# A change to a kernel

A Trainium2 kernel in raw Bass. Each change is traced through the code before it is run; then its result is given, and at the end why.

## The inputs

The reference program's inputs, by name, type and shape:

~~~text
x: float32 [64, 32, 256]
cond_2048: float32 [64, 256]
L0_cond_W_ih: float32 [256, 768]
L0_cond_W_hh: float32 [256, 768]
L0_cond_b_ih: float32 [768]
L0_cond_b_hh: float32 [768]
L0_attn_Wq: float32 [2048, 256]
L0_attn_Wk: float32 [2048, 256]
L0_attn_Wv: float32 [2048, 256]
L0_attn_Wo: float32 [256, 2048]
L0_attn_gq: float32 [128]
L0_attn_gk: float32 [128]
L0_cond2_b: float32 [256]
L0_ffn_w_gate: float32 [1024, 256]
L0_ffn_w_up: float32 [1024, 256]
L0_ffn_w_down: float32 [256, 1024]
L0_ffn_ln_weight: float32 [1024]
L1_cond_W_emb: float32 [256, 512]
L1_cond_b_emb: float32 [512]
L1_cond_g_norm: float32 [256]
L1_cond_W_qkv: float32 [256, 768]
L1_cond_g_q: float32 [16]
L1_cond_g_k: float32 [16]
L1_cond_W_out: float32 [256, 256]
L1_attn_gamma: float32 [256]
L1_attn_Wq: float32 [256, 2048]
L1_attn_Wkv: float32 [256, 256]
L1_attn_Wo: float32 [2048, 256]
L1_ffn_w_fc: float32 [1024, 256]
L1_ffn_w_proj: float32 [256, 1024]
~~~

## The kernel

This version passes the check below. Parts that the changes do not touch are left out, as marked.

~~~python
from contextlib import ExitStack
import numpy as np
import concourse.bass as bass
from concourse import mybir
F32 = mybir.dt.float32
BF16 = mybir.dt.bfloat16
I32 = mybir.dt.int32
ALU = mybir.AluOpType
ACT = mybir.ActivationFunctionType
AX = mybir.AxisListType
P = 128
B, T, D = 64, 32, 256
KD = D // P
H, HD = 16, 128
CD = 16
F = 1024
# ... lines 17 to 22 left out
NA = 8
BA = B // NA
TA = BA * T
GA = TA // P
HU = H // 2
# ... lines 28 to 34 left out
NBLK = 2 * F * D // BLK // P
# ... lines 36 to 49 left out
class Tally:
    def __init__(self, sem, per_trip):
        self.sem, self.per_trip, self.n = sem, per_trip, 0
# ... lines 53 to 58 left out
    def end_trip(self):
        assert self.n == self.per_trip, (self.sem, self.n, self.per_trip)
        self.n = 0
def layers(nc, io, out):
    with ExitStack() as ctx:
# ... lines 64 to 80 left out
        w_big = sb("w_big", [P, 4, KD * H * HD])
        gru_mem = sb("gru_mem", [P, H * CT])
        work = sb("work", [P, 13312])
        probs_t = sb("probs_t", [P, H, P])
        x_res = sb("x_res", [P, G, D])
# ... lines 86 to 91 left out
        fc_t = ffn_mem[:, 0:2 * F].rearrange("p (k n) -> p k n", k=KD)
# ... lines 93 to 96 left out
        psum = ctx.enter_context(nc.psum_tensor("psum", [P, 8, 512], F32))
        def bank(b):
            return psum[:, b, :]
# ... lines 100 to 112 left out
        w_ih = carve(gru_mem, KD * 3 * D).rearrange("p (k n) -> p k n", k=KD)
        w_hh = carve(gru_mem, KD * 3 * D).rearrange("p (k n) -> p k n", k=KD)
# ... lines 115 to 119 left out
        bias_rows = x_res[0:2].rearrange("p g d -> p (g d)")[:, 0:3 * D]
        bias_pick = stats[0:2, 0:3 * P].rearrange("p (j n) -> p j n", j=3)
        cand = probs_t[:, 0, :].rearrange("p (m b) -> p m b", m=2)
        w_emb = sb("w_emb", [P, KD * 2 * D])
        raw = gru_mem[:, 4096:6144], gru_mem[:, 6144:8192], work[:, 10752:12800]
        abs_sums = stats[:, 440:443]
        w5 = work[:, 0:NBLK * BLK]
        w5_tmp = work[:, 4096:4096 + 3 * 6 * PC].rearrange("p (u j n) -> p u j n", u=3, j=6)
# ... lines 128 to 141 left out
        hc = work[:, 0:512].rearrange("p (k n) -> p k n", k=KD)
        qk_raw = work[:, 512:4608].rearrange("p (g s n) -> p g s n", g=GA, s=2)
        v_tok = work[:, 4608:6656].rearrange("p (g n) -> p g n", g=GA)
        qk_t = work[:, 6656:8704].rearrange("p (u s h n) -> p u s h n", u=2, s=2, h=HT)
        sq = work[:, 8704:9728].rearrange("p (u n) -> p u n", u=2)
        att = work[:, 10240:10752].rearrange("p (e j) -> p e j", j=T)
        o_t = gru_mem[:, 0:H * TA].rearrange("p (h n) -> p h n", h=H)
# ... lines 149 to 153 left out
        x_t = work[:, 10752:11264].rearrange("p (k n) -> p k n", k=KD)
        y_t = work[:, 11264:11776].rearrange("p (k n) -> p k n", k=KD)
        y_tok = work[:, 11776:12288].rearrange("p (g n) -> p g n", g=GA)
        yq = work[:, 12288:12544].bitcast(BF16)
        yq_t = work[:, 12544:12800].bitcast(BF16).rearrange("p (k n) -> p k n", k=KD)
        sil = work[:, 12800:13312]
# ... lines 160 to 168 left out
        wo1 = w_all[:, 4096:8192].rearrange("p (h n) -> p h n", h=H)
# ... lines 170 to 172 left out
        o1_t = w_all[:, 11520:15616].rearrange("p (h n) -> p h n", h=H)
        y_buf = w_all[:, 15616:16128].rearrange("p (g n) -> p g n", g=GA)
        eye_pad = w_emb[:].rearrange("p (q n) -> p q n", q=4)
        square_junk = w_emb[:, 0:D]
        first_rows = work[:, 9216:9728].rearrange("p (g n) -> p g n", g=GA)
        x_c, x_r = x_in_buf, x1
        xn = work[:, 0:512].rearrange("p (g n) -> p g n", g=GA)
        xn_t = work[:, 512:1024].rearrange("p (k n) -> p k n", k=KD)
        c_qk = work[:, 1024:2048].rearrange("p (g n) -> p g n", g=GA)
        c_sq = work[:, 2048:3072].rearrange("p (g n) -> p g n", g=GA)
        c_pad = work[:, 3072:5120].rearrange("p (g e d) -> p g e d", g=GA, d=T)
        c_v = work[:, 5120:6144].rearrange("p (g h d) -> p g h d", g=GA, h=H)
        c_qk_t = work[:, 6144:7168].rearrange("p (s q n) -> p s q n", s=2, q=4)
        c_o = work[:, 7168:7680].rearrange("p (q n) -> p q n", q=4)
        c_att = work[:, 7680:8704].rearrange("p (g e j) -> p g e j", g=GA, j=T)
        x_ms, x_rms = stats[:, 0:GA], stats[:, 4:4 + GA]
        NC = GA * 2 * H
# ... lines 190 to 193 left out
        xl = work[:, 8704:9216].rearrange("p (g n) -> p g n", g=GA)
        xl_t = work[:, 9216:9728].rearrange("p (k n) -> p k n", k=KD)
        k_rot = work[:, 9728:10240].rearrange("p (s n) -> p s n", s=2)
        v1 = sb("v1", [P, GA, GB, HD])
        p1_t = work[:, 10496:11520].rearrange("p (g n) -> p g n", g=GA)
        r_att = work[:, 11520:12544].rearrange("p (g e j) -> p g e j", g=GA, j=T)
        q_cos = gru_mem[:, 0:4096].rearrange("p (h n) -> p h n", h=H)
        q_sin = gru_mem[:, 4096:8192].rearrange("p (h n) -> p h n", h=H)
        w5_back = gru_mem[:, 0:NBLK * BLK]
        x3_buf = work[:, 12544:13056].rearrange("p (g n) -> p g n", g=GA)
        h2_t = h_all[:, 0, 1:T + 1, :].rearrange("p t b -> p (t b)").rearrange("p (f n) -> p f n", f=KF)
        states = h_all[:, 1, 1:T + 1, :].rearrange("p t b -> p (t b)")
        x3_t = states[:, 0:512].rearrange("p (k n) -> p k n", k=KD)
        y3_t = states[:, 512:1024].rearrange("p (k n) -> p k n", k=KD)
# ... lines 208 to 240 left out
        wb_in, w_out_in, xc_in, xr_in, y_out = (sem(n) for n in ("wb_in", "w_out_in", "xc_in", "xr_in", "y_out"))
# ... lines 242 to 249 left out
        xl_turned, xlt_on, kv_sum, kr_on, v1_on, qh_sum, q_on, sc_sum, s1_on, z1_on, e1_on, p1_on, pv1_sum, o1_on, \
            wo1_sum, x3_on = \
            (tally(n, k) for n, k in (
                ("xl_turned", 1), ("xlt_on", 1), ("kv_sum", 2), ("kr_on", 1), ("v1_on", 1), ("qh_sum", H), ("q_on", H),
                ("sc_sum", GA), ("s1_on", GA), ("z1_on", GA), ("e1_on", GA), ("p1_on", GA), ("pv1_sum", BA),
                ("o1_on", BA), ("wo1_sum", GA), ("x3_on", GA)))
        x3_turned, xt2_on, conv2_on, fc_sum, relu_on, h2_on, pj_sum, y_on = \
            (tally(n, k) for n, k in (
                ("x3_turned", 1), ("xt2_on", 1), ("conv2_on", 2 * T), ("fc_sum", KF), ("relu_on", KF), ("h2_on", KF),
                ("pj_sum", 1), ("y_on", 1)))
        c_step, r_step = tally("c_step", 26), tally("r_step", 11)
# ... lines 261 to 266 stand in the diff
            return 0 if isinstance(c, int) and c == 0 else 6
        def rz(u):
            return psum[:, 2 * u, :].rearrange("p (m s b) -> p m s b", m=4, s=2)
        def nin(u):
            return psum[:, 2 * u + 1, 0:256].rearrange("p (m s b) -> p m s b", m=2, s=2)
        def nhid(u):
            return psum[:, 2 * u + 1, 256:512].rearrange("p (m s b) -> p m s b", m=2, s=2)
        @block.sync
        def _(sp):
# ... lines 276 to 307 left out
            sp.dma_start(x_c, out[:, GA:2 * GA, :]).then_inc(xc_in, 16)
# ... lines 309 to 313 left out
            sp.dma_start(x_r, out[:, 0:GA, :]).then_inc(xr_in, 16)
            def load_c(c):
                sp.wait_ge(xn_on.sem, c)
                sp.dma_start(x_c, out[:, bass.ds(c * GA, GA), :]).then_inc(xc_in, 16)
            def load_r(c):
                sp.wait_ge(x3_on.sem, c * GA)
                sp.dma_start(x_r, out[:, bass.ds(c * GA, GA), :]).then_inc(xr_in, 16)
            def store(c):
                sp.wait_ge(y_on.sem, c + 1)
                sp.dma_start(out[:, bass.ds(c * GA, GA), :], y_buf).then_inc(y_out, 16)
# ... lines 324 to 336 left out
        def _(pe):
# ... lines 338 to 385 left out
            def tile(j, index, parity, g, h0):
                if not (isinstance(index, int) and index < 2):
                    pe.wait_ge(proj_kept.sem, index - 1)
                for k in range(KD):
                    at = k * H * HD + h0 * HD
# ... lines 391 to 449 left out
            def down(c, g):
# ... lines 451 to 454 left out
                for f in range(KF):
                    mm = pe.matmul(bank(7)[:, 0:D], hq_t[:, f, :], down_q[:, f, :], start=(f == 0), stop=(f == KF - 1))
                mm.then_inc(down_sum.sem, 1)
            def turn_x1(c):
                pe.wait_ge(x1_on.sem, GA * c + GA)
                for k in range(KD):
                    for g in range(GA):
                        mm = pe.transpose(bank(7)[:, k * TA + g * P:k * TA + (g + 1) * P],
# ... lines 463 to 471 left out
            def turn_yq(c):
                pe.wait_ge(yq_on.sem, c + 1)
                for k in range(KD):
                    for g in range(GA):
                        mm = pe.transpose(bank_bf(7)[:, k * TA + g * P:k * TA + (g + 1) * P],
                                          yq[:, g * D + k * P:g * D + (k + 1) * P], ident_bf[:])
                mm.then_inc(yq_turned.sem, 1)
            def residual(c, groups):
                for g in groups:
                    for h in range(H):
                        mm = pe.matmul(bank(wo_bank(c) + g)[:, 0:D], o_t[:, h, g * P:(g + 1) * P],
                                       w_big[:, 3, h * D:(h + 1) * D], start=(h == 0), stop=(h == H - 1))
                    mm.then_inc(wo_sum.sem, 1)
            def chunk(i, attend, ffn, more):
                c = i - 1
                first = isinstance(i, int) and i == 0
# ... lines 488 to 493 left out
                if ffn:
                    pe.wait_ge(ot_on.sem, PAIRS * 2 * i)
                    if not (isinstance(c, int) and c == 0):
# ... lines 497 to 581 left out
            def cond_qk(g):
                for k in range(KD):
                    mm = pe.matmul(bank(5), xn_t[:, k, g * P:(g + 1) * P], w_qkv[:, k, 0:2 * D],
                                   start=(k == 0), stop=(k == KD - 1))
                mm.then_inc(cqkv_sum.sem, 1)
            def cond_v():
                for g in range(GA):
                    for k in range(KD):
                        mm = pe.matmul(bank(4)[:, g * D:(g + 1) * D], xn_t[:, k, g * P:(g + 1) * P],
                                       w_qkv[:, k, 2 * D:3 * D], start=(k == 0), stop=(k == KD - 1))
                mm.then_inc(cqkv_sum.sem, 1)
            def cond_turn(c, g):
# ... lines 594 to 596 left out
                for s in range(2):
                    for q in range(4):
                        mm = pe.transpose(bank(4 + s)[:, q * P:(q + 1) * P],
                                          c_pad[:, g, (s * H + 4 * q):(s * H + 4 * q + 4), :], ident[:])
# ... lines 601 to 619 left out
            def cond_project(c, g):
                pe.wait_ge(co_on.sem, GA * c + g + 1)
                for q in range(4):
                    mm = pe.matmul(bank(c_bank(c) + 1)[:, g * D:(g + 1) * D], c_o[:, q, :], w_out[:, q, :], start=(q == 0), stop=(q == 3))
                mm.then_inc(cw_sum.sem, 1)
            def q_heads(c, heads):
                for h in heads:
# ... lines 627 to 630 left out
                    elif h >= 4:
                        pe.wait_ge(q_on.sem, H * c + h - 3)
                    for k in range(KD):
                        mm = pe.matmul(bank((h + 2) % 4)[:, 0:TA], wq1[:, k, h * HD:(h + 1) * HD], xl_t[:, k, :],
                                       start=(k == 0), stop=(k == KD - 1))
                    mm.then_inc(qh_sum.sem, 1)
            def rot_scores(c, g):
                pe.wait_ge(q_on.sem, H * c + H)
# ... lines 639 to 652 left out
            def rot_project(c, g, heads):
                pe.wait_ge(o1_on.sem, BA * c + BA)
                for h in heads:
                    mm = pe.matmul(bank(2 + g)[:, 0:D], o1_t[:, h, g * P:(g + 1) * P], wo1[:, h, :],
                                   start=(h == 0), stop=(h == H - 1), skip_group_check=True)
                if heads[-1] == H - 1:
                    mm.then_inc(wo1_sum.sem, 1)
            def fc(c):
                for f in range(KF):
# ... lines 662 to 668 stand in the diff
                for k in range(KD):
# ... lines 670 to 675 stand in the diff
                    pe.wait_ge(cs_on.sem, 2 * GA * c)
                channels_first(bank(4), xn).then_inc(xn_turned.sem, 1)
            def chunk1(i, cond, rot, ffn, prep):
                ci, ni = i + 1, i - 1
                if rot:
                    pe.wait_ge(xl_on.sem, i + 1)
                    channels_first(bank(0), xl).then_inc(xl_turned.sem, 1)
                if cond:
# ... lines 684 to 692 stand in the diff
                        for k in range(KD):
                            mm = pe.matmul(bank(1)[:, j * TA:(j + 1) * TA], w_kv[:, k, j * HD:(j + 1) * HD], xl_t[:, k, :],
                                           start=(k == 0), stop=(k == KD - 1))
                    mm.then_inc(kv_sum.sem, 1)
                if cond:
                    pe.wait_ge(cqkv_kept.sem, 3 * ci + 1)
                    cond_qk(1)
                if rot:
# ... lines 701 to 706 left out
                if cond:
                    pe.wait_ge(cqkv_kept.sem, 3 * ci + 3)
                    cond_turn(ci, 0)
                if rot:
                    q_heads(i, (10, 11, 12))
                if cond:
                    cond_scores(ci, 0, 0)
                if rot:
                    q_heads(i, (13, 14, 15))
                if cond:
                    cond_scores(ci, 0, 1)
                if rot:
                    rot_scores(i, 0)
                    rot_scores(i, 1)
                if cond:
# ... lines 722 to 724 left out
                if rot:
                    rot_outputs(i, 0)
                    rot_outputs(i, 1)
                if cond:
                    cond_outputs(ci, 0)
                if rot:
                    rot_project(i, 0, range(0, 8))
                if cond:
                    cond_project(ci, 0)
                    cond_outputs(ci, 1)
                if rot:
                    rot_project(i, 0, range(8, H))
# ... lines 737 to 751 stand in the diff
                            mm = pe.matmul(bank(6)[:, g * D:(g + 1) * D], h2_t[:, f, g * P:(g + 1) * P], proj_t[:, f, :],
                                           start=(f == 0), stop=(f == KF - 1))
                    mm.then_inc(pj_sum.sem, 1)
            c = NA - 1
            turn_rows(0)
            pe.wait_ge(wb_in, 16 * 4)
# ... lines 758 to 772 left out
            pe.wait_ge(w_out_on.sem, 1)
            cond_outputs(0, 0)
            pe.wait_ge(yqt_on.sem, c + 1)
            gate_up(c, 0)
            cond_project(0, 0)
            cond_outputs(0, 1)
            gate_up(c, 1)
# ... lines 780 to 791 stand in the diff
            pe.wait_ge(x2_on.sem, NA * GA)
            chunk1(0, True, True, False, True)
            with pe.Fori(0, NA - 3) as last:
                chunk1(last + 1, True, True, True, True)
            chunk1(NA - 2, True, True, True, False)
            chunk1(NA - 1, False, True, True, False)
            chunk1(NA, False, False, True, False)
        @block.scalar
        def _(act):
# ... lines 801 to 803 left out
            def recurrence(quad, first, last):
                for step in range(4):
# ... lines 806 to 831 left out
                    if step == 3 and not last:
                        absolute(quad + 1, last=isinstance(quad, int) and quad == T // 4 - 2)
            def absolute(quad, last=False):
                act.wait_ge(w5_based.sem, quad + 1)
                if not (isinstance(quad, int) and quad == 0):
# ... lines 837 to 839 left out
                if last:
                    ins = act.activation(last_piece, w5[:, quad * PC:(quad + 1) * PC], ACT.Copy)
                ins.then_inc(shr_pre.sem, 1)
            def raised(quad, g, begin, end):
                if begin == 0:
                    if g == 0:
                        act.wait_ge(shr_pre.sem, quad + 1)
                    if not (isinstance(quad, int) and quad == 0):
# ... lines 848 to 851 left out
            def scaled(quad, g, begin, end):
                if begin == 0 and not (isinstance(quad, int) and quad == 0 and g < 2):
                    act.wait_ge(rest_pool.sem, quad * REST + (0, REST_END[0] - REST, REST_END[0])[g])
                for j, n in list(enumerate(GROUPS[g][BY_DVE[g]:]))[begin:end]:
                    act.activation(w5_scaled[g][j], w5_abs, ACT.Copy, scale=float(1.0 / SHRINKS[n]))\
# ... lines 857 to 869 left out
            const_on.raised_by(act.activation(ident_bf[:], ident[:], ACT.Copy))
            def keep_tile(dst, index, parity):
                act.wait_ge(proj_sum.sem, index + 1)
                act.activation(dst, bank(parity), ACT.Copy).then_inc(proj_kept.sem, 1)
# ... lines 874 to 886 left out
            def take_scores(unit, n):
                act.wait_ge(s_sum.sem, unit * PAIRS + n + 1)
                if not (isinstance(unit, int) and unit == 0) and n == 0:
                    act.wait_ge(p_on.sem, unit)
                for b in range(GB):
                    q = slice(b * T, (b + 1) * T)
                    src = bank(4 + n % 2)[q, :].rearrange("p (h j) -> p h j", h=HT)[:, :, b * T:(b + 1) * T]
                    ins = act.activation(att[q, n * HT:(n + 1) * HT, :], src, ACT.Copy)
                ins.then_inc(s_on.sem, 1)
            def keep_turned(unit, n):
# ... lines 897 to 899 left out
                act.activation(qk_t[:, n % 2, 0], bank(2), ACT.Copy)
                act.activation(qk_t[:, n % 2, 1], bank(3), ACT.Copy, scale=cols[:, GK0:GK0 + 1]).then_inc(t_on.sem, 1)
# ... lines 902 to 904 left out
            def keep_outputs(unit, u, tiles):
                for n in tiles:
# ... lines 907 to 909 left out
                    act.activation(o_t[:, h0:h0 + HT, g * P:(g + 1) * P],
                                   bank(4 + n % 2).rearrange("p (h n) -> p h n", h=HT), ACT.Copy).then_inc(ot_on.sem, 1)
# ... lines 912 to 922 left out
            def keep_hidden(c, g):
# ... lines 924 to 926 left out
                act.activation(hq_t.rearrange("p f n -> p (f n)"), bank_bf(6), ACT.Copy).then_inc(hqt_on.sem, 1)
            def keep_x1(c):
                act.wait_ge(x1_turned.sem, c + 1)
                act.activation(x_t.rearrange("p k n -> p (k n)"), bank(7), ACT.Copy).then_inc(xt_on.sem, 1)
            def keep_y(c):
                act.wait_ge(y_turned.sem, c + 1)
                act.activation(y_tok.rearrange("p g n -> p (g n)"), bank(6), ACT.Copy).then_inc(ytok_on.sem, 1)
            def keep_yq(c):
                act.wait_ge(yq_turned.sem, c + 1)
                act.activation(yq_t.rearrange("p k n -> p (k n)"), bank_bf(7)[:, 0:KD * TA], ACT.Copy)\
# ... lines 937 to 946 left out
            def chunk(i, attend, ffn, more):
                c = i - 1
                first = isinstance(i, int) and i == 0
# ... lines 950 to 1027 left out
            def keep_w5(tiles):
                for n in tiles:
                    act.wait_ge(w5_turned.sem, n + 1)
                    src = bank(2 + n % 2).rearrange("p (j n) -> p j n", j=4)
                    if n < 4:
                        dst = fc_t[:, :, 2 * n * P:(2 * n + 2) * P].rearrange("p k (o n) -> p o k n", o=2)
# ... lines 1034 to 1037 left out
                    w5_kept.raised_by(act.activation(dst, src, ACT.Copy))
            def row_squares(c):
                act.wait_ge(xc_in, 16 * c + 16)
                for g in range(GA):
                    if not (isinstance(c, int) and c == 0 and g == 0):
                        act.wait_ge(xs_on.sem, GA * c + g)
                    act.activation(square_junk, rows_of(c)[:, g, :], ACT.Square, accum_out=x_ms[:, g:g + 1]).then_inc(xs_on.sem, 1)
            def keep_cond_qk(c, g, n):
                act.wait_ge(cqkv_sum.sem, 3 * c + n)
                act.activation(c_qk[:, g, :], bank(5), ACT.Copy).then_inc(cqkv_kept.sem, 1)
            def keep_cond_v(c):
                act.wait_ge(cqkv_sum.sem, 3 * c + 2)
                for g in range(GA):
                    ins = act.activation(c_v[:, g, :, 0:CD], bank(4)[:, g * D:(g + 1) * D]
                                         .rearrange("p (h d) -> p h d", d=CD), ACT.Copy)
                ins.then_inc(cqkv_kept.sem, 1)
            def keep_cond_turned(c, g):
                act.wait_ge(cturned.sem, GA * c + g + 1)
                act.activation(c_qk_t[:, 0].rearrange("p q n -> p (q n)"), bank(4), ACT.Copy)
                act.activation(c_qk_t[:, 1].rearrange("p q n -> p (q n)"), bank(5), ACT.Copy).then_inc(ct_on.sem, 1)
            def take_cond_scores(c, g, half):
                act.wait_ge(cs_sum.sem, 2 * GA * c + 2 * g + half + 1)
                if half == 0 and not (isinstance(c, int) and c == 0):
                    act.wait_ge(cp_on.sem, GA * c - GA + g + 1)
                for b in range(GB):
                    q = slice(b * T, (b + 1) * T)
                    src = psum[q, 4:6, :].rearrange("p r (h j) -> p (r h) j", h=4)[:, :, b * T:(b + 1) * T]
                    ins = act.activation(c_att[q, g, 8 * half:8 * half + 8, :], src, ACT.Copy)
# ... lines 1066 to 1069 left out
            def keep_cond_outputs(c, g):
                act.wait_ge(cpv_sum.sem, GA * c + g + 1)
                if not (isinstance(c, int) and c == 0 and g == 0):
                    act.wait_ge(cw_sum.sem, GA * c + g)
                act.activation(c_o.rearrange("p q n -> p (q n)"), bank(c_bank(c)), ACT.Copy).then_inc(co_on.sem, 1)
            def rot_exps(c, g):
                act.wait_ge(z1_on.sem, GA * c + g + 1)
                act.activation(r_att[:, g], r_att[:, g], ACT.Exp).then_inc(e1_on.sem, 1)
            def keep_rot_outputs(c, g):
                if g == 0 and not (isinstance(c, int) and c == 0):
                    act.wait_ge(wo1_sum.sem, GA * c)
                for n in range(g * GB, (g + 1) * GB):
# ... lines 1082 to 1087 stand in the diff
                    if f >= 2:
                        act.wait_ge(h2_on.sem, KF * c + f - 1)
                    act.activation(relu[:, f % 2, :], bank(f % 2)[:, 0:TA], ACT.Relu).then_inc(relu_on.sem, 1)
            def chunk1(i, cond, rot, ffn, prep):
                ci, ni = i + 1, i - 1
                if rot:
                    act.wait_ge(xl_turned.sem, i + 1)
                    for k in range(KD):
                        ins = act.activation(xl_t[:, k, :], bank(0)[:, k * TA:(k + 1) * TA], ACT.Copy,
                                             scale=cols[:, GM0 + k:GM0 + k + 1])
                    ins.then_inc(xlt_on.sem, 1)
# ... lines 1099 to 1107 stand in the diff
                    act.wait_ge(kv_sum.sem, 2 * i + 2)
                    for b in range(GB):
                        q = slice(b * T, (b + 1) * T)
                        ins = act.activation(v1[q, :, b, :], bank(0)[q, 0:GA * HD].rearrange("p (g n) -> p g n", g=GA), ACT.Copy)
                    ins.then_inc(v1_on.sem, 1)
                if cond:
# ... lines 1114 to 1117 left out
                if rot:
                    rot_exps(i, 0)
                if cond:
                    take_cond_scores(ci, 1, 0)
                if rot:
                    rot_exps(i, 1)
                if cond:
                    take_cond_scores(ci, 1, 1)
                    cond_exps(ci, 0)
                if rot:
                    keep_rot_outputs(i, 0)
                    keep_rot_outputs(i, 1)
                if cond:
                    cond_exps(ci, 1)
                    keep_cond_outputs(ci, 0)
# ... lines 1133 to 1138 stand in the diff
            for n in range(QK_TILES):
                keep_qk(0, True, (n,))
                if n >= 2:
                    act.wait_ge(ss_on.sem, n - 1)
                act.wait_ge(proj_kept.sem, n + 1)
                part = qk_raw[:, n // 4, n // 2 % 2, n % 2 * 512:(n % 2 + 1) * 512]
# ... lines 1145 to 1189 left out
        def _(pool):
# ... lines 1191 to 1235 left out
            def times_scale(quad):
                piece = last_piece if isinstance(quad, int) and quad == PIECES - 1 else w5[:, bass.ds(quad * PC, PC)]
# ... lines 1238 to 1247 left out
            def squares(unit, tiles):
                for n in tiles:
                    g, j, half = n // 4, n // 2 % 2, n % 2
                    pool.wait_ge(proj_kept.sem, unit * TILES + n + 1)
                    if not (isinstance(unit, int) and unit == 0 and n < 2):
# ... lines 1253 to 1280 left out
            def norm_rms(c):
                pool.wait_ge(lv_on.sem, c + 1)
                pool.tensor_tensor(l_r, l_ms, minus_half[:, 0:GA], ALU.pow).then_inc(lr_on.sem, 1)
# ... lines 1284 to 1287 left out
            def chunk1(i, cond, rot, ffn, prep):
                if cond:
                    cond_squares(i + 1)
                if cond:
                    norm_rms(i + 1)
# ... lines 1293 to 1298 left out
            chunk(0, True, False, True)
            with pool.Fori(0, NA - 2) as last:
                chunk(last + 1, True, True, True)
            chunk(NA - 1, True, True, False)
            pool.wait_ge(pv_sum.sem, UNITS * PAIRS)
            pads_on.raised_by(pool.memset(c_pad, 0.0))
            pads_on.raised_by(pool.memset(c_v, 0.0))
# ... lines 1306 to 1314 stand in the diff
            chunk1(NA - 2, True, True, True, False)
            chunk1(NA - 1, False, True, True, False)
            chunk1(NA, False, False, True, False)
        @block.vector
        def _(dve):
            def link(ins, step=prep_step, trip=0, fill=None):
                step.raised_by(ins)
# ... lines 1322 to 1324 left out
            def conv(c, lags, x, y, in_on, halves, conv_on, bias):
                for lag in lags:
                    for k in range(KD):
                        tap = taps[:, k, B - 1 - lag:B - lag]
                        src = x[:, k, :].rearrange("p (b t) -> p b t", t=T)
                        dst = y[:, k, :].rearrange("p (b t) -> p b t", t=T)
                        if lag == 0:
                            if k < halves:
                                dve.wait_ge(in_on.sem, c * halves + k + 1)
                            ins = dve.tensor_scalar(dst, src, tap, bias[:, k:k + 1] if bias is not None else None,
                                                    ALU.mult, ALU.add if bias is not None else ALU.bypass)
                        else:
                            dve.wait_ge(conv_on.sem, 2 * T * c + KD * lag + k - 1)
                            ins = dve.scalar_tensor_tensor(dst[:, :, lag:], src[:, :, :T - lag], tap,
                                                           dst[:, :, lag:], ALU.mult, ALU.add)
                        ins.then_inc(conv_on.sem, 1)
            def rsqrt(link_up, y, x, tmp):
                link_up(dve.tensor_scalar(tmp.bitcast(I32), x.bitcast(I32), 1, None, ALU.logical_shift_right))
                link_up(dve.tensor_scalar(y.bitcast(I32), tmp.bitcast(I32), -1.0, float(0x5f3759df), ALU.mult, ALU.add))
                for _ in range(3):
                    link_up(dve.tensor_tensor(tmp, y, y, ALU.mult))
                    link_up(dve.scalar_tensor_tensor(tmp, tmp, -0.5, x, ALU.mult, ALU.mult))
                    link_up(dve.scalar_tensor_tensor(y, tmp, 1.5, y, ALU.add, ALU.mult))
# ... lines 1348 to 1352 left out
            def piece_in(quad):
# ... lines 1354 to 1356 left out
                if not (isinstance(quad, int) and quad == 0):
# ... lines 1358 to 1362 left out
                in_step.end_trip()
            def piece_out(quad):
                def slink(ins):
                    link(ins, out_step, quad)
                piece = last_piece if isinstance(quad, int) and quad == PIECES - 1 else w5[:, bass.ds(quad * PC, PC)]
# ... lines 1368 to 1372 left out
                slink(dve.scalar_tensor_tensor(pick, pick, 2.0, shrinks.unsqueeze(2).broadcast_to([P, NS, PB]),
                                               ALU.mult, ALU.add))
# ... lines 1375 to 1379 left out
                slink(dve.tensor_scalar(piece, piece, MAGIC, MAGIC, ALU.add, ALU.subtract))
                out_step.end_trip()
            def errors(quad, g):
                if not (isinstance(quad, int) and quad == PIECES - 1 and g == 2):
                    dve.wait_ge(sq_pool.sem, 3 * quad + g + 1)
                dve.wait_ge(sq_act.sem, 3 * quad + g + 1)
                dve.tensor_reduce(err[:, GROUPS[g][0]:GROUPS[g][-1] + 1, :].rearrange("p s b -> p (s b)"),
                                  blocks(w5_tmp[:, g, 0:len(GROUPS[g]), :].rearrange("p j n -> p (j n)")),
                                  AX.X, ALU.add).then_inc(shr_err.sem, 1)
            def round_off(quad, g):
# ... lines 1390 to 1393 left out
                last = isinstance(quad, int) and quad == PIECES - 1 and g == 2
                for j, n in enumerate(GROUPS[g][:None if last else BY_DVE[g]]):
                    tmp = w5_tmp[:, g, j, :]
                    ins = dve.scalar_tensor_tensor(tmp, w5_abs, -float(1.0 / SHRINKS[n]), tmp, ALU.mult, ALU.add)
                ins.then_inc(rest_dve.sem, 1)
            def recurrence(quad, first, last):
                for step in range(4):
# ... lines 1401 to 1406 left out
                    dve.scalar_tensor_tensor(cand, gates[:, 0:2], 1.0, nhid(u)[:, :, s, :], ALU.add, ALU.mult)\
                        .then_inc(cand_in.sem, 1)
                    dve.wait_ge(cand_in.sem, 2 * t + 1)
                    dve.scalar_tensor_tensor(cand, cand, 0.5, nin(u)[:, :, s, :], ALU.mult, ALU.add)\
                        .then_inc(cand_in.sem, 1)
                    dve.scalar_tensor_tensor(keep, gates[:, 2:4], 1.0, h_old, ALU.add, ALU.mult).then_inc(carry_on.sem, 1)
                    dve.tensor_scalar(fresh, gates[:, 2:4], -0.5, 0.5, ALU.mult, ALU.add).then_inc(carry_on.sem, 1)
# ... lines 1414 to 1419 left out
                    dve.scalar_tensor_tensor(h_new, keep, 0.5, fresh, ALU.mult, ALU.add).then_inc(h_on.sem, 1)
# ... lines 1421 to 1445 left out
            for m in range(4):
                src = bank(5)[:, m * B:(m + 1) * B]
                if m < KD:
                    link(dve.tensor_scalar(film[:, 0, m, :], src, cols[:, BE0 + m:BE0 + m + 1], 1.0, ALU.add, ALU.add))
                    film_on.raised_by(dve.tensor_scalar(film[:, 0, m, :], film[:, 0, m, :],
                                                        cols[:, GN0 + m:GN0 + m + 1], None, ALU.mult))
                else:
                    film_on.raised_by(dve.tensor_scalar(film[:, 1, m - KD, :], src, cols[:, BE0 + m:BE0 + m + 1], None,
                                                        ALU.add))
# ... lines 1455 to 1458 left out
            def ternary():
                dve.wait_ge(raw_sum_all.sem, 1)
                link(dve.tensor_scalar(cols[:, WM0:WM0 + 3], bank(7)[:, 0:3], 1.0 / (F * D), 1e-5, ALU.mult, ALU.max))
                link(dve.reciprocal(cols[:, WM0 + 3:WM0 + 6], cols[:, WM0:WM0 + 3]))
                for j, dst in enumerate((gate_q, up_q, down_q)):
                    link(dve.tensor_scalar(raw[j], raw[j], cols[:, WM0 + 3 + j:WM0 + 4 + j], MAGIC, ALU.mult, ALU.add))
                    link(dve.tensor_scalar(raw[j], raw[j], MAGIC, 1.0, ALU.subtract, ALU.min))
                    ternary_on.raised_by(dve.tensor_scalar(dst.rearrange("p a b -> p (a b)"), raw[j], -1.0, None, ALU.max))
            def sums(unit, tiles):
                for n in tiles:
# ... lines 1469 to 1471 left out
                    dve.tensor_reduce(qk_ms[:, at:at + HT], sq[:, n % 2, :].rearrange("p (h d) -> p h d", d=HD),
                                      AX.X, ALU.add).then_inc(ss_on.sem, 1)
            def inverse_rms(unit):
# ... lines 1475 to 1477 left out
                nlink(dve.tensor_scalar(qk_ms, qk_ms, 1.0 / HD, 1e-5, ALU.mult, ALU.add))
                rsqrt(nlink, qk_r, qk_ms, qk_tmp)
                norm_step.end_trip()
# ... lines 1481 to 1485 left out
            def soft_in(unit):
# ... lines 1487 to 1492 left out
                ulink(dve.tensor_tensor(att, att, mask.unsqueeze(1).broadcast_to([P, H, T]), ALU.add))
                ulink(dve.tensor_reduce(row_max, att, AX.X, ALU.max))
                dve.tensor_tensor(att, att, per_row(row_max, T), ALU.subtract).then_inc(z_on.sem, 1)
            def soft_out(unit, first):
# ... lines 1497 to 1499 left out
                ulink(dve.tensor_reduce(row_sum, att, AX.X, ALU.add))
                ulink(dve.reciprocal(row_sum, row_sum))
                ulink(dve.tensor_tensor(att, att, per_row(row_sum, T), ALU.mult))
                soft_step.end_trip()
# ... lines 1504 to 1511 left out
            def quantise_y(c, flink):
# ... lines 1513 to 1519 left out
                for g in range(GA):
                    ins = dve.tensor_scalar(y_tok[:, g, :], y_tok[:, g, :], y_scale[:, g:g + 1], MAGIC, ALU.mult, ALU.add)
# ... lines 1522 to 1539 left out
            def quantise_hidden(c, g, flink):
                dve.wait_ge(hss_on.sem, GA * c + g + 1)
                dve.tensor_scalar(h_ms, h_ss, 1.0 / F, 1e-6, ALU.mult, ALU.add).then_inc(hms_on.sem, 1)
# ... lines 1543 to 1549 left out
                flink(dve.tensor_scalar(hid_w, hid_w, h_f, MAGIC, ALU.mult, ALU.add))
# ... lines 1551 to 1553 left out
            def add_ffn(c, g):
                dve.wait_ge(down_sum.sem, GA * c + g + 1)
                dve.scalar_tensor_tensor(x1[:, g, :], bank(7)[:, 0:D], h_as[g], x1[:, g, :], ALU.mult, ALU.add)\
                    .then_inc(x2_on.sem, 1)
            def add_attention(c, g):
                dve.wait_ge(wo_sum.sem, GA * c + g + 1)
                dve.tensor_tensor(x1[:, g, :], bank(wo_bank(c) + g)[:, 0:D], x_in_buf[:, g, :], ALU.add).then_inc(x1_on.sem, 1)
            def chunk(i, attend, ffn, more):
                c = i - 1
                first = isinstance(i, int) and i == 0
# ... lines 1564 to 1578 left out
                if ffn:
                    dve.wait_ge(x_in, 16 * c + 16)
                    if not (isinstance(c, int) and c == 0):
# ... lines 1582 to 1584 left out
                    conv(c, range(T), x_t, y_t, xt_on, 1, conv_on, cols[:, B0:B0 + KD])
# ... lines 1586 to 1608 left out
                if attend and not more:
                    dve.wait_ge(w_out_in, 16 * 2)
                    w_out_on.raised_by(dve.tensor_tensor(w_out, w_out, eye_pad, ALU.add))
# ... lines 1612 to 1618 left out
                if ffn:
                    add_ffn(c, 1)
                    ffn_step.end_trip()
# ... lines 1622 to 1625 left out
            def normalise_rows(c):
                dve.wait_ge(xs_on.sem, GA * c + GA)
                dve.tensor_scalar(x_ms, x_ms, 1.0 / D, 1e-6, ALU.mult, ALU.add).then_inc(xms_on.sem, 1)
# ... lines 1629 to 1632 left out
            def film_rows(c, clink):
# ... lines 1634 to 1636 left out
                for j, op in ((0, ALU.mult), (1, ALU.add)):
                    for k in range(KD):
                        src = bank(4)[:, k * TA:(k + 1) * TA] if j == 0 else xn_t[:, k, :]
                        ins = dve.tensor_tensor(by_sequence(xn_t[:, k, :]), by_sequence(src), of_sequence(j, k), op)
                    if j == 0:
                        clink(ins)
                ins.then_inc(xnt_on.sem, 1)
            def cond_rms(c, clink):
                for g in range(GA):
                    dve.wait_ge(csq_on.sem, GA * c + g + 1)
                    dve.tensor_reduce(c_ms[:, 32 * g:32 * g + 32], c_sq[:, g, :].rearrange("p (e d) -> p e d", d=CD),
                                      AX.X, ALU.add).then_inc(css_on.sem, 1)
                dve.wait_ge(css_on.sem, GA * c + GA)
                clink(dve.tensor_scalar(c_ms, c_ms, 1.0 / CD, 1e-6, ALU.mult, ALU.add))
                rsqrt(clink, c_r, c_ms, c_tmp)
            def cond_norm(c, g, clink):
                part = c_qk[:, g, :].rearrange("p (e d) -> p e d", d=CD)
                clink(dve.tensor_tensor(c_pad[:, g, :, 0:CD], part, per_row(c_r[:, 32 * g:32 * g + 32], CD), ALU.mult))
                dve.tensor_tensor(c_pad[:, g, H:, 0:CD], c_pad[:, g, H:, 0:CD],
                                  gqk_row[:, 0:1, :].broadcast_to([P, H, CD]), ALU.mult).then_inc(cqn_on.sem, 1)
            def cond_soft_in(c, g, clink):
                dve.wait_ge(cs_on.sem, 2 * GA * c + 2 * g + 2)
                clink(dve.tensor_reduce(c_max, c_att[:, g], AX.X, ALU.max))
                dve.tensor_tensor(c_att[:, g], c_att[:, g], per_row(c_max, T), ALU.subtract).then_inc(cz_on.sem, 1)
            def cond_soft_out(c, g, clink):
                dve.wait_ge(ce_on.sem, GA * c + g + 1)
                clink(dve.tensor_reduce(c_sum, c_att[:, g], AX.X, ALU.add))
                clink(dve.reciprocal(c_sum, c_sum))
                clink(dve.tensor_tensor(c_att[:, g], c_att[:, g], per_row(c_sum, T), ALU.mult))
                if isinstance(c, int) and c == 0 and g == 0:
# ... lines 1667 to 1673 left out
            def layer_norm(c, clink):
                dve.wait_ge(cw_sum.sem, GA * c + GA)
                for g in range(GA):
                    ins = dve.bn_stats(l_bn[:, g, :], bank(c_bank(c) + 1)[:, g * D:(g + 1) * D])
                clink(ins)
                dve.tensor_tensor(l_mean, l_bn[:, :, 1], l_bn[:, :, 4], ALU.add)
                dve.tensor_tensor(l_var, l_bn[:, :, 2], l_bn[:, :, 5], ALU.add)
                clink(dve.tensor_tensor(l_d, l_bn[:, :, 1], l_bn[:, :, 4], ALU.subtract))
                dve.tensor_scalar(l_mean, l_mean, 0.5, None, ALU.mult)
                dve.tensor_scalar(l_var, l_var, 1.0 / D, 1e-5, ALU.mult, ALU.add)
                clink(dve.scalar_tensor_tensor(l_d, l_d, 0.25, l_d, ALU.mult, ALU.mult))
                dve.tensor_tensor(l_ms, l_var, l_d, ALU.add).then_inc(lv_on.sem, 1)
                dve.wait_ge(lr_on.sem, c + 1)
                for g in range(GA):
                    ins = dve.tensor_scalar(xl[:, g, :], bank(c_bank(c) + 1)[:, g * D:(g + 1) * D], l_mean[:, g:g + 1], l_r[:, g:g + 1],
                                            ALU.subtract, ALU.mult)
                ins.then_inc(xl_on.sem, 1)
            def turn_k(c, rlink):
                dve.wait_ge(kv_sum.sem, 2 * c + 1)
                for j, tabs in enumerate(((cos_k, sin_k2), (sin_k, cos_k2))):
                    for s in range(2):
                        ins = dve.tensor_tensor(by_sequence((k_rot, k_tmp)[j][:, s, :]),
                                                by_sequence(bank(1)[:, j * TA:(j + 1) * TA]),
                                                of_step(tabs[s], BA), ALU.mult)
                rlink(ins)
                dve.tensor_tensor(k_rot.rearrange("p s n -> p (s n)"), k_rot.rearrange("p s n -> p (s n)"),
                                  k_tmp.rearrange("p s n -> p (s n)"), ALU.add).then_inc(kr_on.sem, 1)
            def turn_q(c, heads):
                for h in heads:
                    dve.wait_ge(qh_sum.sem, H * c + h + 1)
                    src = by_sequence(bank((h + 2) % 4)[:, 0:TA])
# ... lines 1705 to 1708 left out
            def rot_soft_in(c, g, rlink):
                att1 = r_att[:, g]
                dve.wait_ge(sc_sum.sem, GA * c + g + 1)
                if not (isinstance(c, int) and c == 0):
# ... lines 1713 to 1715 left out
                rlink(dve.tensor_tensor(att1, att1, of_step(mask, H), ALU.add))
                rlink(dve.tensor_reduce(r_max, att1, AX.X, ALU.max))
                dve.tensor_tensor(att1, att1, per_row(r_max, T), ALU.subtract).then_inc(z1_on.sem, 1)
            def rot_soft_out(c, g, rlink):
                att1 = r_att[:, g]
                dve.wait_ge(e1_on.sem, GA * c + g + 1)
                rlink(dve.tensor_reduce(r_sum, att1, AX.X, ALU.add))
# ... lines 1723 to 1728 stand in the diff
                    link(ins, c_step, ci)
# ... lines 1730 to 1737 stand in the diff
                        next(heads, None)
                if rot:
                    turn_k(i, rlink)
                    turn_heads(1)
                if cond:
                    cond_rms(ci, lambda ins: link(ins, c_step, ci, heads))
                    cond_norm(ci, 0, clink)
                    turn_heads(1)
                    cond_norm(ci, 1, clink)
# ... lines 1747 to 1750 left out
                turn_heads(H)
                if rot:
# ... lines 1753 to 1755 left out
                if cond:
                    cond_soft_in(ci, 0, clink)
                if rot:
                    rot_soft_out(i, 1, rlink)
                if cond:
                    cond_soft_out(ci, 0, clink)
                    cond_soft_in(ci, 1, clink)
                conv2(range(4, 10))
                if cond:
                    cond_soft_out(ci, 1, clink)
                conv2(range(10, T))
                if cond:
                    layer_norm(ci, clink)
                    c_step.end_trip()
# ... lines 1770 to 1787 stand in the diff
            normalise_k(0)
            errors(PIECES - 1, 2)
            piece_out(PIECES - 1)
            chunk(0, True, False, True)
            with dve.Fori(0, NA - 2) as last:
                chunk(last + 1, True, True, True)
            chunk(NA - 1, True, True, False)
            def clink(ins):
                link(ins, c_step, 0)
            def flink(ins):
                link(ins, ffn_step, NA - 1)
            def conv1(lags):
                conv(NA - 1, lags, x_t, y_t, xt_on, 1, conv_on, cols[:, B0:B0 + KD])
            c = NA - 1
            film_rows(0, clink)
# ... lines 1803 to 1807 left out
            cond_rms(0, clink)
            dve.wait_ge(pads_on.sem, 4)
            cond_norm(0, 0, clink)
            cond_norm(0, 1, clink)
            conv1(range(8, T))
            cond_soft_in(0, 0, clink)
            quantise_y(c, flink)
            cond_soft_out(0, 0, clink)
            cond_soft_in(0, 1, clink)
            cond_soft_out(0, 1, clink)
# ... lines 1818 to 1829 stand in the diff
            ffn_step.end_trip()
            dve.wait_ge(w5_kept.sem, 8)
            chunk1(0, True, True, False, True)
            with dve.Fori(0, NA - 3) as last:
                chunk1(last + 1, True, True, True, True)
            chunk1(NA - 2, True, True, True, False)
            chunk1(NA - 1, False, True, True, False)
# ... lines 1837 to 1846 left out
def host_layouts(inp):
    a = {k: np.asarray(v) for k, v in inp.items()}
    x, cond = a["x"], a["cond_2048"]
# ... lines 1850 to 1857 left out
    def heads_padded(w):
        padded = np.zeros((4, T, 4, D), np.float32)
        padded[:, :CD] = w.reshape(4, 4, CD, D).transpose(1, 2, 0, 3)
        return np.ascontiguousarray(padded.reshape(P, 4, D))
# ... lines 1862 to 1864 left out
    return {
        "x_steps": np.ascontiguousarray(x.reshape(B, T, KD, P).transpose(3, 2, 1, 0)).reshape(P, KD, T * B),
        "x_tok": np.ascontiguousarray(x.reshape(NTRIP * G, P, D).transpose(1, 0, 2)),
        "condT": np.ascontiguousarray(cond.reshape(B, KD, P).transpose(2, 1, 0)),
# ... lines 1869 to 1894 left out
        "eye_pad": heads_padded(np.eye(D, dtype=np.float32)),
    }
def kernel(**inputs):
# ... lines 1898 to 1902 left out
    out = nc.dram_tensor("out", (P, NTRIP * G, D), F32, kind="ExternalOutput").ap()
    layers(nc, io, out)
    got = run_bass_kernel_spmd(nc, [arrays], core_ids=[0]).results[0]["out"]
    return np.ascontiguousarray(got.reshape(P, NTRIP * G, D).transpose(1, 0, 2)).reshape(B, T, D)
~~~

## The check

Each version is built for the chip and then run in the instruction-level simulator with its race detector on. The run must end, and the outputs must be finite and agree with the reference within bounds. A version can fail by a data race, a semaphore race, a deadlock, NaN or inf, wrong values, a read of memory that it has not written, or a refusal by the build. The simulator fills memory that was never written with NaN and refuses most reads of bytes that still belong to an earlier tile.

## Change 1, to the kernel above

~~~diff
--- before.py
+++ after.py
@@ -261,6 +261,10 @@
         block = ctx.enter_context(nc.Block())
         def rows_of(c):
             return first_rows if isinstance(c, int) and c == 0 else x_c
+        def ffn1(c):
+            if isinstance(c, int) and c == NA - 1:
+                return x_c, *(work[:, j * 512:(j + 1) * 512].rearrange("p (k n) -> p k n", k=KD) for j in range(2))
+            return x3_buf, x3_t, y3_t
         def wo_bank(c):
             return 0 if isinstance(c, int) and c == NA - 1 else 6
         def c_bank(c):
@@ -662,7 +666,7 @@
                     if f >= 2:
                         pe.wait_ge(relu_on.sem, KF * c + f - 1)
                     for k in range(KD):
-                        mm = pe.matmul(bank(f % 2)[:, 0:TA], fc_t[:, k, f * P:(f + 1) * P], y3_t[:, k, :],
+                        mm = pe.matmul(bank(f % 2)[:, 0:TA], fc_t[:, k, f * P:(f + 1) * P], ffn1(c)[2][:, k, :],
                                        start=(k == 0), stop=(k == KD - 1))
                     mm.then_inc(fc_sum.sem, 1)
             def channels_first(dst, src):
@@ -670,6 +674,9 @@
                     for g in range(GA):
                         mm = pe.transpose(dst[:, k * TA + g * P:k * TA + (g + 1) * P], src[:, g, k * P:(k + 1) * P], ident[:])
                 return mm
+            def turn_x3(c):
+                pe.wait_ge(x3_on.sem, GA * c + GA)
+                channels_first(bank(7), ffn1(c)[0]).then_inc(x3_turned.sem, 1)
             def turn_rows(c):
                 pe.wait_ge(xn_on.sem, c + 1)
                 if not (isinstance(c, int) and c == 0):
@@ -684,9 +691,8 @@
                     pe.wait_ge(xnt_on.sem, ci + 1)
                     cond_qk(0)
                     cond_v()
-                if ffn:
-                    pe.wait_ge(x3_on.sem, GA * ni + GA)
-                    channels_first(bank(7), x3_buf).then_inc(x3_turned.sem, 1)
+                if ffn and rot:
+                    turn_x3(ni)
                 if rot:
                     pe.wait_ge(xlt_on.sem, i + 1)
                     for j in range(2):
@@ -737,15 +743,19 @@
                 if cond:
                     cond_project(ci, 1)
                 if rot:
-                    rot_project(i, 1, range(0, 10))
+                    rot_project(i, 1, range(0, 10 if cond else H))
+                if rot and not cond:
+                    turn_x3(i)
                 if ffn:
                     pe.wait_ge(conv2_on.sem, 2 * T * ni + 2 * T)
                     fc(ni)
                 if prep:
                     turn_rows(i + 2)
-                if rot:
+                if rot and cond:
                     rot_project(i, 1, range(10, H))
                 if ffn:
+                    if not rot:
+                        pe.wait_ge(y_on.sem, ni)
                     pe.wait_ge(h2_on.sem, KF * ni + KF)
                     for g in range(GA):
                         for f in range(KF):
@@ -780,12 +790,12 @@
             cond_project(0, 1)
             gate_up(c, 2)
             gate_up(c, 3)
-            turn_rows(1)
             pe.wait_ge(w5_again, 16)
             turn_w5(range(0, 2))
             down_turn(c, 0)
             turn_w5(range(2, 4))
             down(c, 0)
+            turn_rows(1)
             down_turn(c, 1)
             down(c, 1)
             turn_w5(range(4, 8))
@@ -1082,6 +1092,9 @@
                     act.wait_ge(pv1_sum.sem, BA * c + n + 1)
                     act.activation(o1_t[:, :, n * T:(n + 1) * T], bank(2 + n % 2).rearrange("p (h i) -> p h i", h=H),
                                    ACT.Copy).then_inc(o1_on.sem, 1)
+            def keep_x3(c):
+                act.wait_ge(x3_turned.sem, c + 1)
+                act.activation(ffn1(c)[1].rearrange("p k n -> p (k n)"), bank(7), ACT.Copy).then_inc(xt2_on.sem, 1)
             def relus(c):
                 for f in range(KF):
                     act.wait_ge(fc_sum.sem, KF * c + f + 1)
@@ -1099,9 +1112,8 @@
                 if cond:
                     keep_cond_qk(ci, 0, 1)
                     keep_cond_v(ci)
-                if ffn:
-                    act.wait_ge(x3_turned.sem, ni + 1)
-                    act.activation(x3_t.rearrange("p k n -> p (k n)"), bank(7), ACT.Copy).then_inc(xt2_on.sem, 1)
+                if ffn and rot:
+                    keep_x3(ni)
                 if cond:
                     keep_cond_qk(ci, 1, 3)
                 if rot:
@@ -1133,6 +1145,8 @@
                     keep_cond_outputs(ci, 1)
                 if prep:
                     row_squares(i + 2)
+                if rot and not cond:
+                    keep_x3(i)
                 if ffn:
                     relus(ni)
             act.wait_ge(shr_err.sem, 3 * PIECES - 1)
@@ -1306,9 +1320,9 @@
             pads_on.raised_by(pool.memset(v1[:], 0.0))
             cond_squares(0)
             hidden_rms(NA - 1, 0)
-            norm_rms(0)
             row_rms(1)
             hidden_rms(NA - 1, 1)
+            norm_rms(0)
             chunk1(0, True, True, False, True)
             with pool.Fori(0, NA - 3) as last:
                 chunk1(last + 1, True, True, True, True)
@@ -1723,6 +1737,12 @@
                 rlink(dve.reciprocal(r_sum, r_sum))
                 rlink(dve.tensor_tensor(att1, att1, per_row(r_sum, T), ALU.mult))
                 dve.transpose(p1_t[:, g, :], att1.rearrange("p e j -> p (e j)")).then_inc(p1_on.sem, 1)
+            def add_attention1(c):
+                dve.wait_ge(xr_in, 16 * c + 16)
+                for g in range(GA):
+                    dve.wait_ge(wo1_sum.sem, GA * c + g + 1)
+                    dve.tensor_tensor(ffn1(c)[0][:, g, :], bank(2 + g)[:, 0:D], x_r[:, g, :], ALU.add)\
+                        .then_inc(x3_on.sem, 1)
             def chunk1(i, cond, rot, ffn, prep):
                 ci, ni = i + 1, i - 1
                 def clink(ins):
@@ -1730,8 +1750,8 @@
                 def rlink(ins):
                     link(ins, r_step, i)
                 def conv2(lags):
-                    if ffn:
-                        conv(ni, lags, x3_t, y3_t, xt2_on, 1, conv2_on, None)
+                    if ffn and rot:
+                        conv(ni, lags, *ffn1(ni)[1:], xt2_on, 1, conv2_on, None)
                 heads = turn_q(i, range(H)) if rot else iter(())
                 def turn_heads(n):
                     for _ in range(2 * n):
@@ -1770,18 +1790,19 @@
                 if prep:
                     normalise_rows(i + 2)
                     film_rows(i + 2, lambda ins: link(ins, c_step, i + 2))
+                if rot and not cond:
+                    add_attention1(i)
+                    conv(i, range(T), *ffn1(i)[1:], xt2_on, 1, conv2_on, None)
                 if ffn:
                     dve.wait_ge(y_out, 16 * ni + 16)
                     dve.wait_ge(pj_sum.sem, ni + 1)
-                    dve.tensor_tensor(y_buf.rearrange("p g n -> p (g n)"), bank(6), x3_buf.rearrange("p g n -> p (g n)"),
-                                      ALU.add).then_inc(y_on.sem, 1)
-                if rot:
-                    dve.wait_ge(xr_in, 16 * i + 16)
+                    dve.tensor_tensor(y_buf.rearrange("p g n -> p (g n)"), bank(6),
+                                      ffn1(ni)[0].rearrange("p g n -> p (g n)"), ALU.add).then_inc(y_on.sem, 1)
+                if rot and cond:
                     if ffn:
                         dve.wait_ge(y_on.sem, ni + 1)
-                    for g in range(GA):
-                        dve.wait_ge(wo1_sum.sem, GA * i + g + 1)
-                        dve.tensor_tensor(x3_buf[:, g, :], bank(2 + g)[:, 0:D], x_r[:, g, :], ALU.add).then_inc(x3_on.sem, 1)
+                    add_attention1(i)
+                if rot:
                     r_step.end_trip()
             sums(0, range(QK_TILES))
             inverse_rms(0)
@@ -1818,12 +1839,12 @@
             hidden(c, 0, (0, 1))
             weigh(c, 0)
             quantise_hidden(c, 0, flink)
-            layer_norm(0, clink)
-            c_step.end_trip()
             hidden(c, 1, (0, 1))
             weigh(c, 1)
             normalise_rows(1)
             quantise_hidden(c, 1, flink)
+            layer_norm(0, clink)
+            c_step.end_trip()
             film_rows(1, lambda ins: link(ins, c_step, 1))
             add_ffn(c, 0)
             add_ffn(c, 1)
~~~

### Trace

1. Hunks in order.
- `ffn1(c)` gives `x_c`, `work[0:512]` and `work[512:1024]` for integer c = 7, otherwise `x3_buf, x3_t, y3_t`.
- `fc` reads `ffn1(c)[2]`. `turn_x3` writes bank 7, waits `x3_on` and raises `x3_turned`.
- PE `chunk1`: `turn_x3(ni)` only with rot. Without cond, all 16 heads of group 1 are projected first, then `turn_x3(i)`. A `y_on` wait is added when rot is off.
- PE prologue: `turn_rows(1)` (bank 4) moves from before `w5_again` to after `down(c, 0)`.
- ACT: `keep_x3` early with ffn and rot, and again before `relus` for rot without cond.
- Pool: `norm_rms(0)` moves after `hidden_rms(NA - 1, 1)`.
- DVE: `add_attention1`, `conv2` only with rot, a whole `conv(i, range(T), ...)` in trip 7, and y before x3 only with cond.
- DVE prologue: `layer_norm(0)` and `c_step.end_trip()` move after `quantise_hidden(c, 1)`.

2. Which trips take which branch? Trip 0 has ffn off. Trips 1 to 5 pass a register value, so `ffn1` falls to `x3_buf`. Trip 6 has ni = 5, also the old buffers. Trip 7 has i = 7 and ni = 6: old buffers for ni, new ones for i. Trip 8 has ni = 7: new buffers. Each view is [P, 2, 256], the old shape. `x_c` is `x_in_buf`, indexed `[:, g, :]` as `x3_buf` is. Three names replace three, and `*ffn1(ni)[1:]` supplies conv's x and y.

3. Counts for trip 7. `x3_on`: chunks 0 to 6 give 14, and `add_attention1(7)` brings 16. `turn_x3(7)` waits 2*7+2 = 16. `x3_turned` goes 7 to 8, and `keep_x3(7)` waits 8. `xt2_on` reaches 8, and conv with c = 7 and halves = 1 waits 8. `conv2_on` goes from 448 to 512. Its lag waits are 448 + 2*lag + k - 1, and `fc(7)` waits 512. In trip 8 `conv2` does nothing, so nothing is raised twice. `fc(6)` waits 448; later increments come from the same engine in queue order, so 448 still means conv(6).

4. Can trip 7 deadlock? DVE `add_attention1(7)` waits `wo1_sum` 15 and 16. PE raises both before `turn_x3(7)`, because `range(0, 10 if cond else H)` ends at 15 and the test `heads[-1] == H - 1` holds. PE then waits for x3, ACT's `keep_x3(7)` follows, and DVE runs conv(7). PE's `fc(6)` needs only 448, already reached, and ACT's `relus(6)` come after `keep_x3(7)`. DVE reaches y(6) after conv(7) and waits `pj_sum` 7, which needs `fc(6)`, relus and h2, none of them behind y(6). The chain ends.

5. Is `x_c` free when `add_attention1(7)` writes it? Its last rows are c = 7, prepared in trip 5 by `row_squares(7)` and `normalise_rows(7)`. DVE waits `xs_on` for ACT's reads, which themselves follow `xc_in`. `turn_rows(7)` waits `xn_on`, and DVE's film of 7 follows that turn. Prep is off in trips 6 and 7. SP's loop lines are left out; no printed line loads `x_c` past row block 7.

6. `work[0:512]` is `xn`, last read by `turn_rows(7)` on PE, before the `turn_x3(7)` that ACT waits for. `work[512:1024]` is `xn_t`, last read by `cond_qk` and `cond_v` of 7 in trip 6. DVE writes y only after `xt2_on` 8, behind `x3_turned` 8, and matmuls complete in program order as the Trainium skill's TensorE page states. Both ranges are written before use: ACT copies all 512 columns, and lag 0 of conv fills y. Printed work views used in trip 7 begin at 8704, so they do not overlap.

7. Bank 7: `turn_x3(7)` overwrites what `keep_x3(6)` read. DVE waited `xt2_on` 7 for conv(6) before raising x3 of 7, so that read is over. The copy into SBUF has ordinary ACT operands, and the adds have one PSUM input each.

8. Bank 6: pj(7) overwrites what y(6) reads. The old path through `x3_on` is gone in trip 8. The added `pe.wait_ge(y_on.sem, ni)` waits 7, which y(6) brings. In trip 7, pj(6) against y(5): `turn_x3(6)` waited 14, and in trip 6 cond is on, so DVE waited `y_on` 6 before x3 of 6. In trip 7, y(6) reads `x3_buf`, still intact since x3 of 7 went to `x_c`.

9. `fc(7)` writes banks 0 and 1 for f = 0, 1 without a relu wait. PE waited `h2_on` 8*6+8 before pj(6), and each h2 follows its relu. That covers ACT's reads of f = 6, 7 if h2 is made from `relu`; its lines are left out but unchanged.

10. Prologue, pool against DVE. DVE order: hidden 0, rows 1, hidden 1, layer norm. Pool order: `hidden_rms(7, 0)`, `row_rms(1)`, `hidden_rms(7, 1)`, `norm_rms(0)`. They match. The c_step count still ends before film of 1, and `normalise_rows` prints no c_step link, so the count of 26 is unchanged.

11. Prologue, PE. Film of 1 on DVE waits for `turn_rows(1)`, now behind `down(c, 0)`. That needs hidden group 0 quantised, which DVE does earlier. `down(c, 1)` may need `add_ffn(c, 0)` to free bank 7; that lies after film of 1, whose turn precedes `down(c, 1)`. No cycle. `layer_norm` reads bank 1 later; the next printed writer of bank 1 is the key matmul in `chunk1(0)`, behind `xl_on` and `xlt_on`. `turn_w5` uses banks 2 and 3, `down_turn` bank 6 and `down` bank 7.

12. What did the moved wait cover? `turn_rows(1)` waits `xn_on` 2, raised after DVE's hidden(c, 1). It used to hold `turn_w5(range(0, 2))` and `down_turn(c, 0)` until all gate and up results were read. Now `down_turn(c, 0)` may write bank 6 once group 0 is quantised, while hidden(c, 1) may still read the output of `gate_up(c, 2)` and `gate_up(c, 3)`. Which banks `gate_up` uses and what `down_turn` waits for are left out. The printed lines neither show a conflict nor close this one.

13. `turn_rows(1)` itself: `xn_on` 2 and `cs_on` 4 still guard bank 4, and `cond_v` of trip 0 waits `xnt_on` 2.

14. Weighing: the new x3 path for c = 7 closes at every printed access. Its riskiest access is pj(7) over bank 6, closed by `pe.wait_ge(y_on.sem, ni)`. The remaining doubt is the lost `xn_on` hold before `down_turn(c, 0)`, which would be a PSUM race if no unseen wait covers it. A pass is forecast.

Verdict before the run: it passes the check (chance of passing: 70 in 100).

### Result

The version passed the check.

## Why change 1 passed

A near version failed with a data race:

~~~text
PsumBankConflict: PSUM bank conflict (core 0): PE WRITE(psum) and the earlier DVE READ(psum) both use PSUM bank 6, partitions 0-31, and nothing orders them: the earlier instruction is DVE instruction #3120 and engine PE is only synchronized with DVE instructions through #3119.
Prior Instruction I-8468 : DVE TensorTensor wait:S[pj_sum]>=7 out=[dt.float32@w_big_set+15616:[[16384, 128], [1, 512]]] in=[dt.float32@psum_set+3072:[[4096, 128], [1, 512]], dt.float32@work_set+12544:[[13312, 128], [1, 512]]] op=AluOpType.add  update:S[y_on]++1
[cut]
~~~

From that version to this one:

~~~diff
--- before.py
+++ after.py
@@ -755,4 +755,6 @@
                     rot_project(i, 1, range(10, H))
                 if ffn:
+                    if not rot:
+                        pe.wait_ge(y_on.sem, ni)
                     pe.wait_ge(h2_on.sem, KF * ni + KF)
                     for g in range(GA):
~~~

The easiest place to break is PSUM bank 6 in trip 8. There `pj(7)` writes the bank that `y(6)`, the final add of trip 7, reads.

In trips where `if rot and cond:` holds and ffn is on, DVE waits `y_on` for the previous block before `add_attention1`. PE later waits `x3_on`, so that chain also covers the bank 6 read. Trip 7 reverses the order: `add_attention1(7)` and the whole of conv(7) come before `y(6)`. PE's `x3_on` 16 and `conv2_on` 512 therefore say nothing about `y(6)`.

In the near version PE had no other printed wait that covered it. Its message names DVE #3120, a TensorTensor with `S[pj_sum]>=7`, reading `psum_set+3072` (bank 6) and `work_set+12544` (`x3_buf`). This is `y(6)`. PE was synchronized only through #3119, likely conv(7)'s last instruction. The PE write is likely a `pj(7)` matmul.

The passing version adds `pe.wait_ge(y_on.sem, ni)` under `if not rot:`. With ni = 7 it is met only when `y(6)` completes, the seventh increment. The rule that nothing may leave a read and a PE write in the same bank and quadrant (here bank 6, partitions 0-31) unordered comes from the message. The Trainium skill's PSUM page gives the chip's side: such accesses collide if they meet in one bank and quadrant.

The trace in hindsight. The forecast was right. Step 8 decided it: it saw that the `x3_on` path over bank 6 is gone in trip 8 and closed it with `y_on` 7, the line that the near version lacks. Its counts hold on recount: 14 and 16 for `x3_on`, 15 and 16 for `wo1_sum`, 448 and 512 for `conv2_on`, 56 for `h2_on`.

Step 9 rested on the left-out h2 lines, and step 12 on left-out `gate_up` banks and `down_turn` waits. Step 5 relied on SP loop lines that are not printed. The pass settles these doubts for the simulator: it found no conflict from the later `turn_rows(1)`. It settles nothing about the chip.

To carry over. When a peeled last trip moves an add that used to follow a bank's reader to a place before it, check every later writer of that bank for a wait that still covers the reader.
